# Decayed linear attention with layer norm, top-8 routing and gated output

A Trainium2 kernel in Tile, and a series of changes to it. Each change is traced through the code, then its result is given.

The kernel handles four sequences of 512 tokens with 512 features, two per pass over eight groups of two heads, and each step of its main loop works on one (visit, block, head). Weight matrices come through four `raw` slots and are split into F32R high and low halves, so that most products run as three matmul passes; layer norm, the masked `decay` tables, the softmax router and the gates run on the vector, scalar and gpsimd engines. PSUM is shared by four pools of 3, 2, 1 and 2 one-bank slots, and each tile takes its slot at its first write and gives it back after its last accessor. Side work such as norms, transposes, routing and late decay tables is queued in `extras` and run by `tick()` between the parts of a step. The order is the printed one under `tc.manual_schedule()`, with semaphores derived from the tiles each instruction reads and writes.

## The inputs

The reference program's inputs, by name, type and shape:

~~~text
L0_attn_hidden_states: float32 [4, 512, 512]
L0_attn_slope_rate: float32 [16, 1, 1]
L0_attn_w_qkv: float32 [6144, 512]
L0_attn_w_gate: float32 [2048, 512]
L0_attn_w_out: float32 [512, 2048]
L0_attn_norm_w: float32 [2048]
L0_ffn_router_weight: float32 [64, 512]
L0_ffn_router_bias: float32 [64]
L0_ffn_expert_bias: float32 [64, 512]
~~~

## The kernel

This version passes the check below.

~~~python
from contextlib import ExitStack
import concourse.bass as bass
import concourse.tile as tile
from concourse import mybir
from concourse._compat import with_exitstack
from concourse.masks import make_identity
F32 = mybir.dt.float32
F32R = mybir.dt.float32r
AF = mybir.ActivationFunctionType
ALU = mybir.AluOpType
AX = mybir.AxisListType
P = 128
NH = 16
GH = 2
NG = NH // GH
KINDS = ("q", "k", "gate")
PB = 2
TOP_K = 8
LN_EPS = 1e-05
RMS_EPS = 1e-06
PASSES = ((0, 0), (0, 1), (1, 0))
V_PASSES = ((0, 0), (1, 0), (0, 1))
@with_exitstack
def kernel_body(
    ctx: ExitStack,
    tc: tile.TileContext,
    x: bass.AP,
    slope: bass.AP,
    w_head: bass.AP,
    w_v: bass.AP,
    w_o: bass.AP,
    norm_w: bass.AP,
    router_w: bass.AP,
    router_b: bass.AP,
    expert_b: bass.AP,
    out: bass.AP,
):
    nc = tc.nc
    T, F = x.shape
    FC = F // P
    E = expert_b.shape[0]
    N = 512
    B = T // N
    NT = N // P
    NC = NT // 2
    GW = GH * P
    PSUM = bass.MemoryType.PSUM
    const = ctx.enter_context(tc.tile_pool(name="const", bufs=1))
    wp = ctx.enter_context(tc.tile_pool(name="wp", bufs=7))
    rawp = ctx.enter_context(tc.tile_pool(name="rawp", bufs=4))
    xtp = ctx.enter_context(tc.tile_pool(name="xtp", bufs=PB))
    xp = ctx.enter_context(tc.tile_pool(name="xp", bufs=8))
    gp = ctx.enter_context(tc.tile_pool(name="gp", bufs=4))
    wk = ctx.enter_context(tc.tile_pool(name="wk", bufs=2))
    small = ctx.enter_context(tc.tile_pool(name="small", bufs=4))
    ps_mm = ctx.enter_context(tc.tile_pool(name="ps_mm", bufs=3, space=PSUM))
    ps_sc = ctx.enter_context(tc.tile_pool(name="ps_sc", bufs=2, space=PSUM))
    ps_o = ctx.enter_context(tc.tile_pool(name="ps_o", bufs=1, space=PSUM))
    ps_out = ctx.enter_context(tc.tile_pool(name="ps_out", bufs=2, space=PSUM))
    def tok(b, t):
        return bass.ds(b * N + t * P, P)
    xts = {}
    def load_x(b):
        for t in range(NT):
            xt = xp.tile([P, F], F32, tag="x", name=f"x_{b}_{t}")
            nc.sync.dma_start(out=xt, in_=x[tok(b, t), :])
            xts[b, t] = xt
    ws = {}
    queue = []
    loaded = []
    def source(kind, v, h, j):
        g = v % NG
        c2 = FC // 2
        if kind == "wv":
            return w_v[g][:, j * c2 : (j + 1) * c2, :], [P, c2, GW]
        if kind == "router":
            return router_w, [P, FC, E]
        if kind == "wo":
            return w_o[g][:, j, :], [P, F]
        return w_head[g * GH + h, KINDS.index(kind)], [P, FC * P]
    def issue_loads():
        while queue and len(loaded) < 4:
            part = queue.pop(0)
            src, shape = source(*part)
            raw = rawp.tile(shape, F32, tag="raw", name="raw_%s_%s_%s_%s" % part)
            nc.sync.dma_start(out=raw, in_=src)
            loaded.append((part, raw))
    def target(kind, v, h, j):
        if kind in ("wv", "router"):
            if ("wv", v) not in ws:
                ws["wv", v] = const.tile([P, 2, FC, GW + E], F32R, tag="wv", name=f"wv_{v}")
            w = ws["wv", v]
            c2 = FC // 2
            if kind == "router":
                return [w[:, i, :, GW:] for i in range(2)]
            return [w[:, i, j * c2 : (j + 1) * c2, 0:GW] for i in range(2)]
        if kind == "wo":
            if ("wo", v) not in ws:
                ws["wo", v] = const.tile([P, 2, GH, F], F32R, tag="wo", name=f"wo_{v}")
            return [ws["wo", v][:, i, j, :] for i in range(2)]
        w = wp.tile([P, 2, FC * P], F32R, tag="w", name=f"w_{kind}_{v}_{h}")
        ws[kind, v, h] = w
        return [w[:, i, :] for i in range(2)]
    def split_hi(hi, src):
        nc.scalar.copy(hi, src)
    def split_lo(eng, lo, src, hi):
        eng.tensor_tensor(lo, src, hi.bitcast(F32), ALU.subtract)
    def split(hi, lo, src, sub):
        split_hi(hi, src)
        split_lo(sub, lo, src, hi)
    def split_highs(n):
        pairs = []
        for _ in range(n):
            part, raw = loaded.pop(0)
            hi, lo = target(*part)
            split_hi(hi, raw)
            pairs.append((lo, raw, hi))
        return pairs
    def split_lows(pairs):
        for lo, raw, hi in pairs:
            split_lo(nc.gpsimd, lo, raw, hi)
        issue_loads()
    def split_next(n=1):
        for _ in range(n):
            if loaded:
                part, raw = loaded.pop(0)
                split(*target(*part), raw, nc.gpsimd)
                issue_loads()
    slopes = const.tile([P, NH], F32, tag="slopes", name="slopes")
    rb = const.tile([P, E], F32, tag="rb", name="rb")
    nw = const.tile([P, NH], F32, tag="nw", name="nw")
    ident = const.tile([P, P], F32, tag="ident", name="ident")
    ones = const.tile([P, 1], F32, tag="ones", name="ones")
    mhalf = const.tile([P, NT], F32, tag="mhalf", name="mhalf")
    dist = gp.tile([P, 2, P], F32, tag="g", name="dist")
    left = const.tile([P, 2], F32, tag="left", name="left")
    def make_first():
        nc.gpsimd.memset(mhalf, -0.5)
        make_identity(nc, ident)
        nc.gpsimd.memset(ones, 1.0)
    def make_dist():
        nc.gpsimd.iota(
            dist[:, 0, :], pattern=[[-1, P]], base=0, channel_multiplier=1,
            allow_small_or_imprecise_dtypes=True,
        )
        nc.gpsimd.iota(
            dist[:, 1, :], pattern=[[-1, P]], base=-1, channel_multiplier=0,
            allow_small_or_imprecise_dtypes=True,
        )
        nc.gpsimd.iota(
            left, pattern=[[-P, 2]], base=1 - P, channel_multiplier=1,
            allow_small_or_imprecise_dtypes=True,
        )
    decay = const.tile([P, NH, 2, P], F32, tag="decay", name="decay")
    kdecay = const.tile([P, 2, NH], F32, tag="kdecay", name="kdecay")
    bdecay = const.tile([P, NH], F32, tag="bdecay", name="bdecay")
    def make_slopes():
        nc.vector.tensor_scalar(dist[:, 0, :], dist[:, 0, :], 0.0, None, ALU.min)
        for i in range(2):
            nc.scalar.activation(kdecay[:, i], slopes, AF.Exp, scale=left[:, i : i + 1])
        nc.scalar.activation(bdecay, slopes, AF.Exp, scale=-float(P))
    def make_decay(a, z):
        for h in range(a, z):
            nc.scalar.activation(decay[:, h], dist, AF.Exp, scale=slopes[:, h : h + 1])
    def mask_decay(a, z):
        nc.gpsimd.affine_select(
            decay[:, a:z, 0, :], decay[:, a:z, 0, :], pattern=[[0, z - a], [1, P]],
            compare_op=ALU.is_ge, fill=0.0, base=0, channel_multiplier=-1,
        )
    stats = [const.tile([P, NT, 2], F32, tag=f"stats{b}", name=f"stats{b}") for b in range(B)]
    rstd = [const.tile([P, NT], F32, tag=f"rstd{b}", name=f"rstd{b}") for b in range(B)]
    rms = [const.tile([P, NT], F32, tag=f"rms{b}", name=f"rms{b}") for b in range(B)]
    sumw = [const.tile([P, NT], F32, tag=f"sumw{b}", name=f"sumw{b}") for b in range(B)]
    xnT, acc, wT, scores, sq = {}, {}, {}, {}, {}
    def normalise(eng, dst, src, b, t):
        eng.tensor_scalar(
            dst, src, stats[b][:, t, 0:1], rstd[b][:, t : t + 1], ALU.subtract, ALU.mult
        )
    def rsqrt(dst, var, scale, eps, name):
        n = dst.shape[1]
        v = small.tile([P, NT], F32, tag="var", name=f"v_{name}")
        nc.vector.tensor_scalar(v[:, 0:n], var, scale, eps, ALU.mult, ALU.add)
        nc.gpsimd.tensor_tensor(dst, v[:, 0:n], mhalf[:, 0:n], ALU.pow)
    def measure(b, t):
        st = small.tile([P, nc.vector.BN_STATS_DIM], F32, tag="bn", name=f"bn_{b}_{t}")
        nc.vector.bn_stats(st, xts[b, t])
        return st
    def aggregate(b, t, st):
        nc.vector.bn_aggr(stats[b][:, t, :], st)
    def measure_all(b, t):
        aggregate(b, t, measure(b, t))
    def measured(b, a, z):
        rsqrt(rstd[b][:, a:z], stats[b][:, a:z, 1], 1.0, LN_EPS, f"ln{b}_{a}")
    def norm(b, t):
        normalise(nc.vector, xts[b, t], xts[b, t], b, t)
    def transpose(b, t, pool=ps_out, tag="out"):
        if b not in xnT:
            xnT[b] = xtp.tile([P, 2, FC, N], F32R, tag="xnT", name=f"xnT_{b}")
        pt = pool.tile([P, FC, P], F32, tag=tag, name=f"pt_{b}_{t}")
        for c in range(FC):
            nc.tensor.transpose(pt[:, c, :], xts[b, t][:, bass.ts(c, P)], ident)
        split_hi(xnT[b][:, 0, :, bass.ts(t, P)], pt)
        return pt
    def transpose_lo(b, t, pt):
        xT = xnT[b][:, :, :, bass.ts(t, P)]
        split_lo(nc.vector, xT[:, 1], pt, xT[:, 0])
    def prep_transpose(b, t):
        transpose_lo(b, t, transpose(b, t))
    def route(b):
        sc = scores[b]
        top = small.tile([P, NT], F32, tag="top", name=f"top_{b}")
        nc.vector.reduce_max(top, sc, axis=AX.X)
        nc.vector.tensor_tensor(sc, sc, top[:, :, None].to_broadcast([P, NT, E]), ALU.subtract)
        nc.scalar.activation(sc, sc, AF.Exp)
    def route_norm(b):
        sc = scores[b]
        den = small.tile([P, NT], F32, tag="den", name=f"den_{b}")
        nc.vector.reduce_sum(den, sc, axis=AX.X)
        nc.vector.reciprocal(den, den)
        nc.vector.tensor_tensor(sc, sc, den[:, :, None].to_broadcast([P, NT, E]), ALU.mult)
    def route_best(b):
        sc = scores[b]
        best = small.tile([P, NT, TOP_K], F32, tag="best", name=f"best_{b}")
        rest = wk.tile([P, NT, E], F32, tag="sg", name=f"rest_{b}")
        for t in range(NT):
            nc.vector.max(best[:, t, :], sc[:, t, :])
            nc.vector.match_replace(rest[:, t, :], best[:, t, :], sc[:, t, :], 0.0)
        nc.vector.reduce_sum(sumw[b], best, axis=AX.X)
        nc.vector.tensor_tensor(sc, sc, rest, ALU.subtract)
    def route_split(b):
        sc = scores[b]
        hi = small.tile([P, NT, E], F32R, tag="whi", name=f"whi_{b}", bufs=1)
        both = xp.tile([P, NT, 2, E], F32, tag="x", name=f"wboth_{b}")
        nc.vector.tensor_copy(hi, sc)
        nc.vector.tensor_copy(both[:, :, 0, :], hi.bitcast(F32))
        nc.vector.tensor_tensor(both[:, :, 1, :], sc, hi.bitcast(F32), ALU.subtract)
        wT[b] = both
    def route_transpose(b):
        both = wT[b]
        pw = ps_mm.tile([P, NT, P], F32, tag="mm", name=f"pw_{b}")
        for t in range(NT):
            nc.tensor.transpose(pw[:, t, :], both[:, t].rearrange("p a e -> p (a e)"), ident)
        wT[b] = wk.tile([P, NT, P], F32R, tag="wT", name=f"wT_{b}")
        nc.scalar.copy(wT[b], pw)
    ebs = const.tile([P, 2, F], F32R, tag="ebs", name="ebs")
    def load_eb():
        raw = xp.tile([P, F], F32, tag="x", name="raw_eb")
        nc.sync.dma_start(out=raw[0:E, :], in_=expert_b)
        nc.sync.dma_start(out=raw[E : 2 * E, :], in_=expert_b)
        xts["eb"] = raw
    def split_eb():
        split(ebs[:, 0, :], ebs[:, 1, :], xts["eb"], nc.gpsimd)
    gates = {}
    def ffn(b, t, pool=gp, tag="g"):
        u = pool.tile([P, F], F32, tag=tag, name=f"u_{b}_{t}")
        normalise(nc.vector, u, xts[b, t], b, t)
        pu = ps_out.tile([P, F], F32, tag="out", name=f"pu_{b}_{t}")
        for i in range(2):
            nc.tensor.matmul(pu, wT[b][:, t, :], ebs[:, i, :], start=(i == 0), stop=(i == 1))
        nc.vector.scalar_tensor_tensor(u, u, sumw[b][:, t : t + 1], pu, ALU.mult, ALU.add)
        gates[b, t] = u
    def ffn_silu(b, t):
        u = gates[b, t]
        sg = wk.tile([P, F], F32, tag="sq", name=f"sgu_{b}_{t}", bufs=1)
        nc.scalar.activation(sg, u, AF.Sigmoid)
        nc.gpsimd.tensor_tensor(u, u, sg, ALU.mult)
    def silu(dst, ps, name):
        sg = wk.tile([P, N], F32, tag="sg", name=f"sg_{name}")
        sg = sg[:, 0 : ps.shape[1]]
        nc.scalar.activation(sg, ps, AF.Sigmoid)
        nc.vector.tensor_tensor(dst, ps, sg, ALU.mult)
    def nm(s):
        return "%d_%d_%d" % s
    def project(s, kind, between=None):
        v, b, h = s
        ps = ps_mm.tile([P, N], F32, tag="mm", name=f"p_{kind}_{nm(s)}")
        w = ws[kind, v, h]
        n = FC * len(PASSES)
        i = 0
        for c in range(FC):
            if c == FC - 1 and between is not None:
                between()
            for wi, xi in PASSES:
                nc.tensor.matmul(
                    ps, w[:, wi, bass.ts(c, P)], xnT[b][:, xi, c, :],
                    start=(i == 0), stop=(i == n - 1),
                )
                i += 1
        return ps
    qs, qr, ks, kr, gts, vs, vr, at, kd, st, qd, ys = ({} for _ in range(12))
    def chunks(a):
        return a.rearrange("p (c i m) -> p c i m", i=2, m=P)
    def proj_q(s):
        q = wk.tile([P, N], F32, tag="q", name=f"q_{nm(s)}", bufs=1)
        silu(q, project(s, "q"), f"q_{nm(s)}")
        qs[s] = q
    def split_q(s):
        r = wk.tile([P, 2, N], F32R, tag="qr", name=f"qr_{nm(s)}", bufs=1)
        split(r[:, 0], r[:, 1], qs[s], nc.gpsimd)
        qr[s] = r
    def proj_k(s):
        k = wk.tile([P, N], F32, tag="k", name=f"k_{nm(s)}", bufs=1)
        silu(k, project(s, "k"), f"k_{nm(s)}")
        ks[s] = k
    def split_k(s):
        r = wk.tile([P, 2, NC, P], F32R, tag="kr", name=f"kr_{nm(s)}", bufs=1)
        split(r[:, 0], r[:, 1], chunks(ks[s])[:, :, 0, :], nc.vector)
        kr[s] = r
    def proj_gate(s, between=None):
        gt = wk.tile([P, N], F32, tag="gate", name=f"gt_{nm(s)}")
        nc.scalar.activation(gt, project(s, "gate", between), AF.Sigmoid)
        gts[s] = gt
    def v_tiles(v, b):
        g = v % NG
        vs[v, b] = wk.tile([P, NT, GW], F32, tag="v", name=f"v_{v}_{b}")
        if g == 0:
            scores[b] = wk.tile([P, NT, E], F32, tag="scores", name=f"scores_{b}")
    def v_width(v):
        return GW + E if v % NG == 0 else GW
    def v_ticks(v):
        return NT // (N // v_width(v))
    def v_passes(ps, v, b, t, passes):
        w = ws["wv", v]
        width = v_width(v)
        for xi, wi in passes:
            for c in range(FC):
                nc.tensor.matmul(
                    ps, xnT[b][:, xi, c, bass.ts(t, P)], w[:, wi, c, 0:width],
                    start=((xi, wi) == V_PASSES[0] and c == 0),
                    stop=((xi, wi) == V_PASSES[-1] and c == FC - 1),
                )
    def v_done(ps, v, b, t0, per):
        dst = vs[v, b][:, t0 : t0 + per, :].rearrange("p t w -> p (t w)")
        silu(dst, ps[:, 0 : per * GW], f"v_{v}_{b}_{t0}")
        if v % NG == 0:
            nc.vector.tensor_tensor(scores[b][:, t0, :], ps[:, GW : GW + E], rb, ALU.add)
    def proj_v(v, b):
        v_tiles(v, b)
        width = v_width(v)
        per = N // width
        for t0 in range(0, NT, per):
            ps = ps_mm.tile([P, N], F32, tag="mm", name=f"p_v_{v}_{b}_{t0}")
            for t in range(t0, t0 + per):
                v_passes(ps[:, bass.ts(t - t0, width)], v, b, t, V_PASSES)
            v_done(ps, v, b, t0, per)
            tick()
    def head(s):
        return (s[0] % NG) * GH + s[2]
    def scores_qk(s, pool=ps_sc, tag="sc"):
        v, b, h = s
        hd = head(s)
        q, k = chunks(qs[s]), chunks(ks[s])
        d0, d1 = decay[:, hd, 0, None, :], decay[:, hd, 1, None, :]
        pa = ps_sc.tile([P, NC, 2, P], F32, tag="sc", name=f"sa_{nm(s)}")
        for c in range(NC):
            for i, (ki, qi) in enumerate(PASSES):
                nc.tensor.matmul(
                    pa[:, c], kr[s][:, ki, c], chunks(qr[s][:, qi])[:, c],
                    start=(i == 0), stop=(i == len(PASSES) - 1),
                )
        pb = pool.tile([P, 2, 2, P], F32, tag=tag, name=f"sb_{nm(s)}")
        for i in range(2):
            nc.tensor.transpose(pb[:, 0, i], k[:, 0, i], ident)
        for c in range(NC):
            nc.tensor.matmul(pb[:, 1, c], k[:, c, 1], q[:, c, 1], start=True, stop=True)
        a = wk.tile([P, NC, 2, P], F32, tag="sg", name=f"at_{nm(s)}")
        nc.vector.tensor_tensor(a[:, :, 0], pa[:, :, 0], d0.to_broadcast([P, NC, P]), ALU.mult)
        nc.vector.scalar_tensor_tensor(
            a[:, :, 1], pa[:, :, 1], kdecay[:, 0, hd : hd + 1], d1.to_broadcast([P, NC, P]),
            ALU.mult, ALU.mult,
        )
        ah = wk.tile([P, NC, 2, P], F32R, tag="ah", name=f"ah_{nm(s)}", bufs=1)
        split_hi(ah, a)
        ab = wk.tile([P, NC, P], F32, tag="ab", name=f"ab_{nm(s)}", bufs=1)
        nc.vector.tensor_tensor(ab, pb[:, 1], d0.to_broadcast([P, NC, P]), ALU.mult)
        kd[s] = wk.tile([P, 2, P], F32, tag="kd", name=f"kd_{nm(s)}", bufs=1)
        for i in range(2):
            nc.scalar.activation(
                kd[s][:, i], pb[:, 0, i], AF.Copy, scale=kdecay[:, 1 - i, hd : hd + 1]
            )
        al = wk.tile([P, NC, 2, P], F32R, tag="al", name=f"al_{nm(s)}", bufs=1)
        split_lo(nc.vector, al, a, ah)
        at[s] = (ah, al, ab)
        d = wk.tile([P, 2, P], F32, tag="qd", name=f"qd_{nm(s)}", bufs=1)
        nc.vector.tensor_tensor(d[:, 0], q[:, 1, 0], decay[:, hd, 1], ALU.mult)
        nc.vector.scalar_tensor_tensor(
            d[:, 1], q[:, 1, 1], bdecay[:, hd : hd + 1], decay[:, hd, 1], ALU.mult, ALU.mult
        )
        qd[s] = d
    def split_qv(s):
        v, b, h = s
        d = qd[s]
        dh = wk.tile([P, 2, P], F32R, tag="qh", name=f"qh_{nm(s)}", bufs=1)
        dl = wk.tile([P, 2, P], F32R, tag="ql", name=f"ql_{nm(s)}", bufs=1)
        split(dh, dl, d, nc.vector)
        qd[s] = (dh, dl)
        r = wk.tile([P, 2, NC, P], F32R, tag="vr", name=f"vr_{nm(s)}", bufs=1)
        split(r[:, 0], r[:, 1], vs[v, b][:, 0:NT:2, bass.ts(h, P)], nc.gpsimd)
        vr[s] = r
    def states(s):
        v, b, h = s
        ps = ps_sc.tile([P, P], F32, tag="sc", name=f"ss_{nm(s)}")
        for i in range(2):
            nc.tensor.matmul(
                ps, kd[s][:, i], vs[v, b][:, i, bass.ts(h, P)], start=(i == 0), stop=(i == 1)
            )
        r = wk.tile([P, 2, P], F32R, tag="st", name=f"st_{nm(s)}", bufs=1)
        split(r[:, 0], r[:, 1], ps, nc.vector)
        st[s] = r
    def attend_matmul(s, pool=ps_o, tag="o"):
        v, b, h = s
        po = pool.tile([P, N], F32, tag=tag, name=f"o_{nm(s)}")
        ah, al, ab = at[s]
        for c in range(NC):
            o = chunks(po)[:, c]
            terms = [(vr[s][:, vi, c], (ah, al)[ai][:, c]) for vi, ai in PASSES]
            if c > 0:
                terms += [(st[s][:, si], qd[s][qi]) for si, qi in PASSES]
            for i, (w, m) in enumerate(terms):
                nc.tensor.matmul(o, w, m, start=(i == 0), stop=(i == len(terms) - 1))
                if i == 0:
                    nc.tensor.matmul(
                        o[:, 1], vs[v, b][:, 2 * c + 1, bass.ts(h, P)], ab[:, c],
                        start=False, stop=False,
                    )
        return po
    def attend(s):
        po = attend_matmul(s)
        mul_gate(s, po)
        split_y(s)
        square(s, po)
    def mul_gate(s, po):
        hd = head(s)
        ys[s] = wk.tile([P, N], F32, tag="sg", name=f"yf_{nm(s)}")
        nc.vector.scalar_tensor_tensor(
            ys[s], po, nw[:, hd : hd + 1], gts[s], ALU.mult, ALU.mult
        )
    def split_y(s, between=None):
        y = ys[s]
        yh = wk.tile([P, N], F32R, tag="yh", name=f"yh_{nm(s)}")
        split_hi(yh, y)
        yl = wk.tile([P, N], F32R, tag="yl", name=f"yl_{nm(s)}")
        ys[s] = (yh, yl)
        if between is not None:
            between()
        split_lo(nc.vector, yl, y, yh)
    def square(s, po):
        b, hd = s[1], head(s)
        if hd == 0:
            sq[b] = wk.tile([P, N], F32, tag="sqs", name=f"sqs_{b}")
            nc.scalar.activation(sq[b], po, AF.Square)
        else:
            s1 = wk.tile([P, N], F32, tag="sq", name=f"sq_{nm(s)}", bufs=1)
            nc.scalar.activation(s1, po, AF.Square)
            nc.gpsimd.tensor_tensor(sq[b], sq[b], s1, ALU.add)
    def sum_squares(b):
        var = small.tile([P, NT], F32, tag="var", name=f"v_rms{b}")
        mean(var, sq[b], RMS_EPS, b)
        nc.gpsimd.tensor_tensor(rms[b], var, mhalf, ALU.pow)
    def mean(dst, squares, plus, name):
        ps = ps_mm.tile([P, NT], F32, tag="mm", name=f"ssq_{name}")
        for t in range(NT):
            nc.tensor.matmul(
                ps[:, t : t + 1], squares[:, bass.ts(t, P)], ones, start=True, stop=True
            )
        scale = 1.0 / (NH * P)
        if isinstance(plus, float):
            nc.vector.tensor_scalar(dst, ps, scale, plus, ALU.mult, ALU.add)
        else:
            nc.vector.scalar_tensor_tensor(dst, ps, scale, plus, ALU.mult, ALU.add)
    def proj_tile(ps, v, b, t, heads):
        w = ws["wo", v]
        for h in heads:
            for j, (yi, wi) in enumerate(PASSES):
                nc.tensor.matmul(
                    ps, ys[v, b, h][yi][:, bass.ts(t, P)], w[:, wi, h, :],
                    start=(h == 0 and j == 0), stop=(h == GH - 1 and j == len(PASSES) - 1),
                )
    def finish(ps, b, t, mul):
        a, u, xt = acc[b][:, t, :], gates[b, t], xts[b, t]
        nc.vector.tensor_tensor(a, a, ps, ALU.add)
        mul.tensor_tensor(u, u, a, ALU.mult)
    def store(b, t):
        u = gates[b, t]
        nc.vector.scalar_tensor_tensor(
            u, u, rms[b][:, t : t + 1], xts[b, t], ALU.mult, ALU.add
        )
        nc.sync.dma_start(out=out[tok(b, t), :], in_=u)
    def scale_acc(b, t):
        a = acc[b][:, t, :]
        nc.gpsimd.tensor_tensor(a, a, gates[b, t], ALU.mult)
    def out_proj(v, b, ts=range(NT), alternate=False):
        g = v % NG
        if g == 0 and ts[0] == 0:
            acc[b] = wk.tile([P, NT, F], F32, tag="acc", name=f"acc_{b}")
        for t in ts:
            ps = ps_out.tile([P, F], F32, tag="out", name=f"out_{v}_{b}_{t}")
            proj_tile(ps, v, b, t, range(GH))
            a = acc[b][:, t, :]
            if g == 0:
                nc.vector.tensor_copy(a, ps)
            elif g < NG - 1:
                nc.vector.tensor_tensor(a, a, ps, ALU.add)
            else:
                finish(ps, b, t, nc.vector if alternate and t % 2 else nc.gpsimd)
                if t == 0:
                    sum_squares(b)
        if g == NG - 1 and len(ts) == NT:
            e = tiles(store, b)
            for i, f in enumerate((do(*e[0:2]), do(*e[2:]))):
                extras[i + 1 : i + 2] = [do(*extras[i + 1 : i + 2], f)]
    def out_proj_last(s):
        v, b, h = s
        var = small.tile([P, NT], F32, tag="var", name=f"v_rms{b}")
        mean(var, sq[b], RMS_EPS, f"{b}_0")
        po = attend_matmul(s, ps_mm, "mm")
        s1 = wk.tile([P, N], F32, tag="sq", name=f"sq_{nm(s)}", bufs=1)
        nc.scalar.activation(s1, po, AF.Square)
        mul_gate(s, po)
        pss = []
        def heads(t, hs):
            if 0 in hs:
                pool, tag = (ps_out, "out") if t < 2 else (ps_sc, "sc")
                pss.append(pool.tile([P, F], F32, tag=tag, name=f"out_{v}_{b}_{t}"))
            proj_tile(pss[t], v, b, t, hs)
        heads(0, range(0, h))
        split_y(s, lambda: mean(var, s1, var, f"{b}_1"))
        nc.gpsimd.tensor_tensor(rms[b], var, mhalf, ALU.pow)
        heads(1, range(0, h))
        heads(2, range(0, h))
        heads(0, [h])
        heads(1, [h])
        heads(2, [h])
        heads(3, range(0, GH))
        def base(t):
            a, r = acc[b][:, t, :], rms[b][:, t : t + 1]
            if t < 2:
                nc.vector.scalar_tensor_tensor(a, a, r, xts[b, t], ALU.mult, ALU.add)
            else:
                nc.scalar.activation(a, a, AF.Copy, scale=r)
                nc.gpsimd.tensor_tensor(a, a, xts[b, t], ALU.add)
        def mul(t):
            u, r = gates[b, t], rms[b][:, t : t + 1]
            nc.vector.scalar_tensor_tensor(u, pss[t], r, u, ALU.mult, ALU.mult)
        def add(t, eng):
            a, u = acc[b][:, t, :], gates[b, t]
            eng.tensor_tensor(u, u, a, ALU.add)
            (nc.sync if t % 2 else nc.scalar).dma_start(out=out[tok(b, t), :], in_=u)
        base(2)
        base(3)
        for t in range(2):
            base(t)
            mul(t)
            add(t, nc.gpsimd)
        for t in range(2, NT):
            mul(t)
            add(t, nc.vector)
    extras = []
    ticks = [0]
    def tick():
        n = -(-len(extras) // max(ticks[0], 1))
        ticks[0] -= 1
        for _ in range(n):
            f = extras.pop(0)
            if f is not None:
                f()
    def tiles(f, b, *args):
        return [lambda t=t: f(b, t, *args) for t in range(NT)]
    def pair(fs, gs):
        return [f for both in zip(fs, gs) for f in both]
    def do(*fs):
        return lambda: [f() for f in fs]
    def norms(b):
        m, n = tiles(measure_all, b), tiles(norm, b)
        return [do(*m[0:2]), do(*m[2:], lambda: measured(b, 0, NT)), do(*n[0:2]), do(*n[2:])]
    def ffns(b, *args):
        return pair(tiles(ffn, b, *args), tiles(ffn_silu, b))
    def extras_of(v, at_step):
        p, g = visits[v]
        b0 = p * PB
        more = p + 1 < B // PB
        if (g, at_step) == (0, 0):
            return norms(1) if p == 0 else ffns(b0 - 1) + norms(b0 + 1)[0:2]
        if (g, at_step) == (0, 1):
            e = tiles(prep_transpose, b0 + 1)
            if p == 0:
                return [do(load_eb, e[0])] + e[1:]
            return [do(*norms(b0 + 1)[2:]), do(*e[0:2]), do(*e[2:])]
        for b, gb, sb in ((0, 0, 2), (1, 1, 0)):
            if (g, at_step) == (gb, sb):
                e = [lambda: route(b0 + b)]
                if p == 0 and b == 1:
                    e += [lambda: make_decay(11, NH), lambda: mask_decay(11, NH)]
                return [None, do(*e), lambda: route_norm(b0 + b), lambda: route_best(b0 + b)]
        if (g, at_step) in ((1, 1), (1, 3)):
            b = b0 + at_step // 2
            e = [lambda: route_split(b), None, lambda: route_transpose(b)]
            return [split_eb] + e if p == 0 and b == 0 else e
        if (g, at_step) == (NG - 2, 2):
            return [lambda: load_x(b0), lambda: load_x(b0 + (2 if more else 1))]
        if (g, at_step) == (NG - 1, 0):
            return ffns(b0)
        if (g, at_step) == (NG - 1, 1):
            return norms(b0 + 2) if more else ffns(b0 + 1, rawp, "raw")[:3]
        if (g, at_step) == (NG - 1, 2):
            if more:
                return [None] * 3 + tiles(prep_transpose, b0 + 2)[0:2]
            return ffns(b0 + 1, rawp, "raw")[3:] + tiles(scale_acc, b0 + 1)
        if (g, at_step) == (NG - 1, 3) and more:
            return tiles(prep_transpose, b0 + 2)[2:] + [lambda: load_x(b0 + 1), lambda: load_x(b0 + 3)]
        return []
    def splits_of(v, at_step):
        return (3, 2, 1, 5 if (v + 1) % NG == 0 else 4)[at_step]
    visits = [(p, g) for p in range(B // PB) for g in range(NG)]
    steps = [
        (v, p * PB + b, h)
        for v, (p, g) in enumerate(visits) for b in range(PB) for h in range(GH)
    ]
    for v in range(len(visits)):
        first = v == 0
        if first:
            queue += [("wv", v, None, 0), ("wv", v, None, 1), ("router", v, None, 0)]
            queue += [(k, v, 0, 0) for k in KINDS]
        else:
            queue += [("wv", v, None, 0), ("wv", v, None, 1)]
            if v % NG == 0:
                queue += [("router", v, None, 0)]
        queue += [(k, v, 1, 0) for k in KINDS] + [("wo", v, None, 0), ("wo", v, None, 1)]
        if v + 1 < len(visits):
            queue += [(k, v + 1, 0, 0) for k in KINDS]
    def start():
        load_x(0)
        nc.scalar.dma_start(out=slopes, in_=slope.to_broadcast([P, NH]))
        issue_loads()
        nc.sync.dma_start(out=rb, in_=router_b.to_broadcast([P, E]))
        nc.sync.dma_start(out=nw, in_=norm_w)
        load_x(1)
        make_first()
        make_dist()
        v_tiles(0, 0)
        pts, pss = [], []
        pools = ((ps_out, "out"), (ps_out, "out"), (ps_sc, "sc"), (ps_sc, "sc"))
        def tp(t):
            pts.append(transpose(0, t, *pools[t]))
        def vp(t, i):
            if i == 0:
                pool, tag = (ps_mm, "mm") if t < 3 else (ps_o, "o")
                pss.append(pool.tile([P, N], F32, tag=tag, name=f"p_v_0_0_{t}"))
            v_passes(pss[t][:, 0 : v_width(0)], 0, 0, t, [V_PASSES[i]])
        make_slopes()
        make_decay(0, 3)
        stat = measure(0, 0)
        for t in range(NT):
            aggregate(0, t, stat)
            measured(0, t, t + 1)
            if t + 1 < NT:
                stat = measure(0, t + 1)
            norm(0, t)
            if t == 0:
                los = split_highs(2)
            tp(t)
            if t == 0:
                los += split_highs(1)
            if t == 2:
                transpose_lo(0, 0, pts[0])
                vp(0, 0)
        split_lows(los)
        vp(1, 0)
        los = split_highs(1)
        make_decay(3, 11)
        for t in range(1, NT):
            transpose_lo(0, t, pts[t])
        split_lows(los)
        vp(0, 1)
        vp(2, 0)
        vp(1, 1)
        vp(3, 0)
        vp(2, 1)
        vp(3, 1)
        for t in range(NT):
            vp(t, 2)
            v_done(pss[t], 0, 0, t, 1)
        split_next(2)
        mask_decay(0, 3)
        mask_decay(3, 11)
    start()
    last = len(steps) - 1
    for i, s in enumerate(steps[:-1]):
        v, b, h = s
        at_step = (b % PB) * GH + h
        prev = steps[i - 1] if i >= 1 else None
        done = steps[i - 2] if i >= 2 and steps[i - 2][2] == GH - 1 else None
        with_v = h == 0 and i > 0
        extras += extras_of(v, at_step)
        ticks[0] = (2 if done is not None else 4) + (v_ticks(v) if with_v else 0) + 1
        nsplit = splits_of(v, at_step)
        if prev is not None:
            scores_qk(prev)
        proj_q(s)
        if prev is not None:
            split_qv(prev)
        if done is None:
            tick()
        proj_k(s)
        split_q(s)
        split_next(nsplit > 3)
        if done is None:
            tick()
        if done is not None:
            out_proj(*done[:2])
        split_k(s)
        if prev is not None:
            states(prev)
        tick()
        split_next(nsplit > 0)
        split_next(nsplit > 2)
        proj_gate(s)
        tick()
        split_next(nsplit > 1)
        split_next(nsplit > 4)
        if with_v:
            proj_v(v, b)
        tick()
        if prev is not None:
            attend(prev)
        ticks[0] = 1
        tick()
    s, prev, done = steps[-1], steps[-2], steps[-3]
    scores_qk(prev)
    proj_q(s)
    split_qv(prev)
    proj_k(s)
    split_q(s)
    split_k(s)
    out_proj(*done[:2], range(0, 1), True)
    states(prev)
    out_proj(*done[:2], range(1, NT - 1), True)
    po = attend_matmul(prev)
    square(prev, po)
    store(done[1], 0)
    store(done[1], 1)
    scores_qk(s, ps_mm, "mm")
    out_proj(*done[:2], range(NT - 1, NT))
    store(done[1], 2)
    split_qv(s)
    mul_gate(prev, po)
    proj_gate(s, lambda: states(s))
    store(done[1], 3)
    split_y(prev)
    out_proj_last(s)
def kernel(**inputs):
    import numpy as _np
    import concourse.bacc as _bacc
    import concourse.tile as _tile
    from concourse import mybir as _mybir
    from concourse.bass_utils import run_bass_kernel_spmd as _run
    a = {k.split("_", 2)[2]: _np.asarray(v) for k, v in inputs.items()}
    x = a["hidden_states"]
    F = x.shape[-1]
    FC = F // P
    wr = a["w_qkv"].reshape(NH, 3, P, FC, P)
    wg = a["w_gate"].reshape(NH, 1, P, FC, P)
    w_head = _np.concatenate([wr[:, 0:2], wg], axis=1).transpose(0, 1, 4, 3, 2)
    w_v = wr[:, 2].reshape(NG, GH, P, FC, P).transpose(0, 4, 3, 1, 2).reshape(NG, P, FC, GH * P)
    w_o = a["w_out"].reshape(F, NG, GH, P).transpose(1, 3, 2, 0)
    arrays = {
        "x": x.reshape(-1, F),
        "slope": a["slope_rate"].reshape(1, NH),
        "w_head": w_head.reshape(NH, 3, P, FC * P),
        "w_v": w_v,
        "w_o": w_o,
        "norm_w": a["norm_w"].reshape(NH, P).T,
        "router_w": a["router_weight"].reshape(-1, FC, P).transpose(2, 1, 0),
        "router_b": a["router_bias"].reshape(1, -1),
        "expert_b": a["expert_bias"],
    }
    arrays = {f"in_{k}_dram": _np.ascontiguousarray(v) for k, v in arrays.items()}
    nc = _bacc.Bacc("TRN2", target_bir_lowering=False, num_devices=1)
    args = [
        nc.dram_tensor(k, v.shape, _mybir.dt.from_np(v.dtype), kind="ExternalInput").ap()
        for k, v in arrays.items()
    ]
    T = arrays["in_x_dram"].shape[0]
    args.append(nc.dram_tensor("out_dram", (T, F), F32, kind="ExternalOutput").ap())
    with _tile.TileContext(nc) as tc:
        with tc.manual_schedule():
            kernel_body(tc, *args)
    r = _run(nc, [arrays], core_ids=[0])
    return r.results[0]["out_dram"].reshape(x.shape)
~~~

## The check

Each version is built for the chip and then run in the instruction-level simulator with its race detector on. The run must end, and the outputs must be finite and agree with the reference within bounds. A version can fail by a data race (a PSUM bank conflict among them), a semaphore race, a deadlock, NaN or inf, wrong values, a read of memory that it has not written, or a refusal by the build. The simulator fills memory that was never written with NaN and refuses most reads of bytes that still belong to an earlier tile. Tile gives a tile its slot at its first write; tiles of one tag take their slots in the order in which the code first writes them, while other ready work may be reordered; a deadlock over slots is found when the kernel is built.

## Change 1, to the kernel above

~~~diff
--- before.py
+++ after.py
@@ -205,7 +205,8 @@
         xT = xnT[b][:, :, :, bass.ts(t, P)]
         split_lo(nc.vector, xT[:, 1], pt, xT[:, 0])
     def prep_transpose(b, t):
-        transpose_lo(b, t, transpose(b, t))
+        pools = ((ps_out, "out"), (ps_mm, "mm"))
+        transpose_lo(b, t, transpose(b, t, *pools[t // 2]))
     def route(b):
         sc = scores[b]
         top = small.tile([P, NT], F32, tag="top", name=f"top_{b}")
~~~

The change makes `prep_transpose` take its PSUM tile from `ps_out` for the first two token tiles of a block and from `ps_mm` for the last two, instead of always from `ps_out`. Two things are to be checked: whether every `mm` tile gets a slot whose earlier holder is released without waiting on later work, and whether `split_hi` and `transpose_lo` both read `pt` before its slot is rewritten.

`pools[t // 2]` gives `(ps_out, "out")` to t = 0 and 1 and `(ps_mm, "mm")` to t = 2 and 3. `pt` is `[P, FC, P]` in F32, 4 × 128 × 4 = 2048 bytes per partition, one bank, so it fits a slot of either tag. `prep_transpose` only runs from `tick()`, and each `tick()` stands after helpers that have already issued the readers of their own `mm` tile: `proj_q` and `proj_k` through `silu`, `proj_gate` through its Sigmoid, `proj_v` through `v_done`. The `mm` tiles of `start` are read by `v_done` before the first step. `route_transpose` and `mean` also issue the reader of their `mm` tile before they return, and the `mm` tiles after the loop follow every `prep_transpose`. So each of the three slots passes on from a tile whose readers need only earlier data.

`transpose` writes four column blocks of `pt`, and `split_hi` copies the tile on the scalar engine. `transpose_lo` subtracts from the same `pt` on the vector engine inside the same call. Both reads precede any later tile of the tag, and a slot is released after all accessors of its tile, so the next writer waits for both.

Verdict: it passes the check.

Result: the version passed the check.

## Change 2, on top of change 1

~~~diff
--- before.py
+++ after.py
@@ -20,6 +20,7 @@
 RMS_EPS = 1e-06
 PASSES = ((0, 0), (0, 1), (1, 0))
 V_PASSES = ((0, 0), (1, 0), (0, 1))
+WARM = 20
 @with_exitstack
 def kernel_body(
     ctx: ExitStack,
@@ -138,6 +139,10 @@
         nc.gpsimd.memset(mhalf, -0.5)
         make_identity(nc, ident)
         nc.gpsimd.memset(ones, 1.0)
+    def warm_up():
+        ps = ps_o.tile([P, P], F32, tag="o", name="warm")
+        for _ in range(WARM):
+            nc.tensor.transpose(ps, ident, ident)
     def make_dist():
         nc.gpsimd.iota(
             dist[:, 0, :], pattern=[[-1, P]], base=0, channel_multiplier=1,
@@ -587,11 +592,12 @@
             if p == 0:
                 return [do(load_eb, e[0])] + e[1:]
             return [do(*norms(b0 + 1)[2:]), do(*e[0:2]), do(*e[2:])]
-        for b, gb, sb in ((0, 0, 2), (1, 1, 0)):
+        for b, gb, sb in ((0, 0, 3), (1, 1, 0)):
             if (g, at_step) == (gb, sb):
                 e = [lambda: route(b0 + b)]
-                if p == 0 and b == 1:
-                    e += [lambda: make_decay(11, NH), lambda: mask_decay(11, NH)]
+                if p == 0:
+                    d = ((6, 11), (11, NH))[b]
+                    e += [lambda: make_decay(*d), lambda: mask_decay(*d)]
                 return [None, do(*e), lambda: route_norm(b0 + b), lambda: route_best(b0 + b)]
         if (g, at_step) in ((1, 1), (1, 3)):
             b = b0 + at_step // 2
@@ -638,6 +644,7 @@
         load_x(1)
         make_first()
         make_dist()
+        warm_up()
         v_tiles(0, 0)
         pts, pss = [], []
         pools = ((ps_out, "out"), (ps_out, "out"), (ps_sc, "sc"), (ps_sc, "sc"))
@@ -657,23 +664,23 @@
             if t + 1 < NT:
                 stat = measure(0, t + 1)
             norm(0, t)
+            tp(t)
             if t == 0:
                 los = split_highs(2)
-            tp(t)
-            if t == 0:
+            if t == 1:
                 los += split_highs(1)
             if t == 2:
                 transpose_lo(0, 0, pts[0])
                 vp(0, 0)
+                vp(1, 0)
+                vp(2, 0)
+                make_decay(3, 6)
         split_lows(los)
-        vp(1, 0)
         los = split_highs(1)
-        make_decay(3, 11)
         for t in range(1, NT):
             transpose_lo(0, t, pts[t])
         split_lows(los)
         vp(0, 1)
-        vp(2, 0)
         vp(1, 1)
         vp(3, 0)
         vp(2, 1)
@@ -682,8 +689,7 @@
             vp(t, 2)
             v_done(pss[t], 0, 0, t, 1)
         split_next(2)
-        mask_decay(0, 3)
-        mask_decay(3, 11)
+        mask_decay(0, 6)
     start()
     last = len(steps) - 1
     for i, s in enumerate(steps[:-1]):
~~~

The change adds dummy transposes through `warm_up`, reorders weight splits and first value passes in `start`, and builds `decay` in smaller portions, moving the first block's routing one step later. Two things are to be checked: whether every head of `decay` is computed and masked before `scores_qk` reads it, and whether `vp(0, 0)`, `vp(1, 0)` and `vp(2, 0)` follow the writes of all the halves they read.

`start` computes heads 0 to 2 with `make_decay(0, 3)` and heads 3 to 5 with `make_decay(3, 6)`; `mask_decay(0, 6)` at its end covers these six. Heads 6 to 10 are made and masked in the extras of loop index 3, heads 11 to 15 in those of index 4, and the closing `tick()` of a step empties `extras`. `head(s)` is `(s[0] % NG) * GH + s[2]`, so head 6 belongs to visit 3 and is read at index 13. All 16 heads are ready before their first reader.

`V_PASSES[0]` is (0, 0), so `vp(t, 0)` reads high halves only. `split_highs(2)` at t = 0 writes both value parts, `split_highs(1)` at t = 1 the router columns, and `tp(0)` to `tp(2)` write the token halves. All of this stands before the three calls at t = 2. Their tiles take exactly the three `mm` slots, while `vp(3, 0)` takes the single `o` slot, which the unread `warm` tile leaves after its 20 transposes.

Verdict: it passes the check.

Result: the version passed the check.

## Change 3, on top of change 2

~~~diff
--- before.py
+++ after.py
@@ -210,8 +210,7 @@
         xT = xnT[b][:, :, :, bass.ts(t, P)]
         split_lo(nc.vector, xT[:, 1], pt, xT[:, 0])
     def prep_transpose(b, t):
-        pools = ((ps_out, "out"), (ps_mm, "mm"))
-        transpose_lo(b, t, transpose(b, t, *pools[t // 2]))
+        transpose_lo(b, t, transpose(b, t))
     def route(b):
         sc = scores[b]
         top = small.tile([P, NT], F32, tag="top", name=f"top_{b}")
~~~

The change makes `prep_transpose` call `transpose` with its default pool again, so all four token tiles of a block use `ps_out` and none uses `ps_mm`. Two things are to be checked: whether the two `out` slots serve `prep_transpose`, `ffn` and `out_proj` without a circular wait, and whether `split_hi` and `transpose_lo` both finish with `pt` before a later `out` tile takes its slot.

`ps_out` has `bufs=2`, and after `start` its tag `out` is taken by `pt` here, `pu` in `ffn`, `ps` in `out_proj` and two tiles in `out_proj_last`. `ffn` issues two matmuls and then the `scalar_tensor_tensor` that reads `pu`. `out_proj` issues six matmuls per token tile and then one vector instruction that reads `ps`. Neither calls `tick()` between its first write and that read, so no `prep_transpose` falls inside. Every reader needs its own tile and earlier data only, so the third tile in order always finds a holder that will be released. The two tiles of `out_proj_last` fill both slots and no `out` tile follows them.

`transpose` writes `pt` and `split_hi` copies it on the scalar engine; `transpose_lo` then reads `pt` and the copied half on the vector engine. Both belong to one `prep_transpose` call. The slot is released after both accessors, so the tile two places later waits for both. The `out` tiles of `start` are read by its own `transpose_lo` calls before the loop.

Verdict: it passes the check.

Result: the version passed the check.

## Change 4, on top of change 2

~~~diff
--- before.py
+++ after.py
@@ -592,12 +592,11 @@
             if p == 0:
                 return [do(load_eb, e[0])] + e[1:]
             return [do(*norms(b0 + 1)[2:]), do(*e[0:2]), do(*e[2:])]
-        for b, gb, sb in ((0, 0, 3), (1, 1, 0)):
+        for b, gb, sb in ((0, 0, 2), (1, 1, 0)):
             if (g, at_step) == (gb, sb):
                 e = [lambda: route(b0 + b)]
-                if p == 0:
-                    d = ((6, 11), (11, NH))[b]
-                    e += [lambda: make_decay(*d), lambda: mask_decay(*d)]
+                if p == 0 and b == 1:
+                    e += [lambda: make_decay(11, NH), lambda: mask_decay(11, NH)]
                 return [None, do(*e), lambda: route_norm(b0 + b), lambda: route_best(b0 + b)]
         if (g, at_step) in ((1, 1), (1, 3)):
             b = b0 + at_step // 2
~~~

The change moves the first block's routing back to step 2 of the first visit and leaves `make_decay(11, NH)` with its mask as the only `decay` work in `extras_of`. Two things are to be checked: whether `scores[0]` is complete when `route` reads it at that step, and whether the remaining `make_decay` and `mask_decay` calls cover every head that `scores_qk` reads.

`v_done` in `start` writes `scores[0][:, t0, :]` for t0 = 0 to 3, and all four writes are issued before the main loop. `route` for block 0 now comes from the extras of loop index 2, and its `reduce_max` reads the same tile, so it follows them. `scores[0]` is complete there.

The remaining calls are `make_decay(0, 3)` and `make_decay(3, 6)` in `start` and `make_decay(11, NH)` in the extras of visit 1. They write 3 + 3 + 5 = 11 of the 16 heads of `decay`; the masks cover heads 0 to 5 and 11 to 15. No line writes heads 6 to 10.

`head(s)` uses heads 0 to 5 in visits 0 to 2, which are read at indices 1 to 12. At index 13 `scores_qk(prev)` has `prev` = (3, 0, 0), so `hd` = 3 × 2 + 0 = 6. Its `nc.vector.tensor_tensor(a[:, :, 0], pa[:, :, 0], d0.to_broadcast([P, NC, P]), ALU.mult)` reads `decay[:, 6, 0]`, bytes that were never written. A chip would multiply the attention scores by leftover SBUF content.

Verdict: it reads memory that it has not written, or goes out of bounds.

Result: the version read memory that it had not written, or went out of bounds.

~~~text
RuntimeError: Attempt to read data for sbuf tensor decay_101 (id: 14) accessed memory that's uninitialized
~~~

## Change 5, on top of change 2

~~~diff
--- before.py
+++ after.py
@@ -664,10 +664,10 @@
             if t + 1 < NT:
                 stat = measure(0, t + 1)
             norm(0, t)
+            if t == 0:
+                los = split_highs(2)
             tp(t)
             if t == 0:
-                los = split_highs(2)
-            if t == 1:
                 los += split_highs(1)
             if t == 2:
                 transpose_lo(0, 0, pts[0])
~~~

The change puts the first two weight high-part splits in `start` before `tp(0)` and the third right after it, instead of after `tp(0)` and `tp(1)`. Two things are to be checked: whether the scalar copies from `raw` wait on nothing that needs a later transpose or split, and whether all three high parts and the matching `los` entries are in place before `vp(0, 0)` and `split_lows` use them.

`issue_loads()` in `start` fetches four parts: two value parts, the router and one q head. `rawp` has `bufs=4`, so each takes a free slot. `split_hi` is `nc.scalar.copy(hi, src)`, and its first target is the first `wv` tile of its tag. The first two copies therefore wait for their own loads and for the scalar work ahead of them, `make_slopes` and `make_decay(0, 3)`, which read `slopes`, `left` and `dist`. The router copy stands behind the `split_hi` of `tp(0)`, whose four transposes are issued earlier and read only the normalised tile and `ident`. Nothing in this chain needs a later transpose or split.

`split_highs(2)` returns two `(lo, raw, hi)` entries and `split_highs(1)` adds the third, all at t = 0. `vp(0, 0)` is issued at t = 2 and reads columns 0 to 319 of the high half: 256 from the two value parts and 64 from the router. `split_lows(los)` follows the loop, subtracts for all three entries on gpsimd, and only then calls `issue_loads()`, which fetches three parts into the slots those entries free.

Verdict: it passes the check.

Result: the version passed the check.
